# Depthwise-convolution MLP block followed by a windowed four-direction selective scan

A Trainium2 kernel in raw Bass, and a series of changes to it. Each change is traced through the code, then its result is given.

layer0 computes a convolution, layer normalisation, GELU MLP, layer scale and instance normalisation per image and stores the results to `act_d` and `base_d` in DRAM. layer1 takes tiles of 512 tokens (eight 8 × 8 windows) and runs a selective scan over rows and columns, forward and reversed, then gates, projects and adds the result to the base. Each compute engine runs its own `body(b)` of 48 steps per tile, the front end working on tile b + 1 and the back end on tile b - 1. Many of its TensorE results pass through one PSUM tensor, `pp`, whose uses follow the list `PP`: `pp_ready` counts the TensorE writes, `pp_read` counts the reads, and `uses_before` turns a name into a count. The sync queue moves step sizes, C rows, inputs and outputs, ordered by semaphores counting 16 per DMA.

## The inputs

The reference program's inputs, by name, type and shape:

~~~text
x: float32 [32, 96, 56, 56]
L0_conv_conv_w: float32 [96, 1, 7, 7]
L0_conv_conv_b: float32 [96]
L0_conv_ln_g: float32 [96]
L0_conv_ln_b: float32 [96]
L0_conv_w1: float32 [96, 384]
L0_conv_b1: float32 [384]
L0_conv_w2: float32 [384, 96]
L0_conv_b2: float32 [96]
L0_conv_layer_scale: float32 [96, 1, 1]
L1_conv_gamma: float32 [96]
L1_conv_beta: float32 [96]
L1_conv_alpha: float32 []
L1_conv_ln1_g: float32 [96]
L1_conv_ln1_b: float32 [96]
L1_conv_in_proj_w: float32 [96, 384]
L1_conv_conv_w: float32 [192, 1, 3, 3]
L1_conv_conv_b: float32 [192]
L1_conv_x_proj_w: float32 [4, 38, 192]
L1_conv_dt_w: float32 [4, 192, 6]
L1_conv_dt_b: float32 [4, 192]
L1_conv_A_logs: float32 [768, 16]
L1_conv_Ds: float32 [768]
L1_conv_outnorm_g: float32 [192]
L1_conv_outnorm_b: float32 [192]
L1_conv_out_proj_w: float32 [192, 96]
~~~

## The kernel

This version passes the check below. Parts that the changes do not touch are left out, as marked.

~~~python
from contextlib import ExitStack
import concourse.bass as bass
from concourse import mybir
F32 = mybir.dt.float32
F32R = mybir.dt.float32r
ALU = mybir.AluOpType
ACT = mybir.ActivationFunctionType
C = 96
H = W = 56
PIX = H * W
ROWS = 8
RT = ROWS * W
NR = H // ROWS
STEPS = 2 * NR
HID = 4 * C
HC3 = HID // 128
TAPS = 7
HALF = TAPS // 2
PROWS = HALF + 1
PLOW = [0, TAPS - 1]
PCOLS = TAPS + len(PLOW)
XROWS = H + HALF
CS = 8
WPX = CS * CS
NWX = W // CS
WPI = (H // CS) * NWX
TW = 8
TOK = TW * WPX
DN = 2 * C
NS = 16
RK = 6
JB = 64
NJ = DN // JB
JC = 32
NJC = DN // JC
NG = 128 // JC
MG = NS // NG
WPS = TW // 2
STEP = WPS * MG * WPX
TQ = 64
NE = WPX // TQ
PHASE_J = [0, 1, 0, 1, 2, 3, 2, 3, 4, 5, 4, 5]
PHASE_H = [0, 0, 1, 1] * 3
LAST_STEP = [18, 22]
UPP = len(PHASE_J)
SPP = 2 * UPP
UNITS = 2 * UPP
STEPS1 = 2 * SPP
CD = (2, 2, 2, WPS, NG, MG, WPX)
INPUTS = 2 * NE * NG
LNEPS = 1e-5
ROOT_RESET = 2.0 ** 45
A_LEAST = 1e-20
SP_B = (0.28829348, 0.93149294)
SP_P = (0.26548769, 0.45459964)
NSLOT = 6
SCRATCH = 2048
def rev(ap, n):
    return ap[:, n - 1::-1]
def windows(ap):
    return ap.rearrange("p (w i j) -> p w i j", i=CS, j=CS)
def turned(ap):
    return ap.rearrange("p (w i j) -> p w j i", i=CS, j=CS)
def layer0(nc, x, conv_w, conv_b, ln_g, ln_b, w1, b1, w2, b2, layer_scale, gamma, beta, alpha, act_d, base_d):
    NB = x.shape[0]
    ctx = ExitStack()
    with ctx:
        def sb(name, shape, dt=F32):
            return ctx.enter_context(nc.sbuf_tensor(name, shape, dt))
        def ps(name, shape):
            return ctx.enter_context(nc.psum_tensor(name, shape, F32))
        def sem(name):
            return ctx.enter_context(nc.semaphore(name))
# ... lines 74 to 137 left out
        LOADS = (3 * PROWS + 1) * 16
        WLOADS = (3 * PROWS + 3 * HALF * len(PLOW) + 12) * 16
        with nc.Block() as block:
# ... lines 141 to 191 left out
                def store(b, par):
                    cols = bass.ds(b * PIX, PIX)
                    pool.dma_start(act_d[:, cols], acted[:, par, :]).then_inc(stored[par], 16)
                    pool.dma_start(base_d[:, cols], mixed[:, par, :]).then_inc(stored[par], 16)
# ... lines 196 to 241 left out
                def body(i, last=False):
                    for s in range(STEPS):
                        n = i * STEPS + s
                        more = not (last and s == STEPS - 1)
                        pe.wait_ge(xn_done, n + 1)
                        for k in range(HC3):
                            nc.tensor.matmul(hid_p[k][:, 0:RT], w1g[:, 128 * k:128 * k + 128], xn[:],
                                             start=True, stop=True).then_inc(up_done, 1)
                        if more:
                            normalise_1(n + 1)
                        conv_ahead(i, s + 2, 0, last)
                        if more:
                            normalise_2(n + 1)
                        conv_ahead(i, s + 2, 1, last)
                        for k in range(HC3):
                            pe.wait_ge(gelu_done, n * HC3 + k + 1)
                            done = nc.tensor.matmul(out_p[:, 0:RT], w2_s[:, k, :], hid[:, k, :],
                                                    start=k == 0, stop=k == HC3 - 1)
                        done.then_inc(down_done, 1)
                        conv_ahead(i, s + 2, 2, last)
# ... lines 262 to 272 left out
            def _(act):
                act.wait_ge(loaded_w, WLOADS)
                act.wait_ge(consts, 10)
                def squares(n):
                    act.wait_ge(cen_done, n + 1)
                    nc.scalar.activation(sq[:], cen_p[:, 0:RT], ACT.Square).then_inc(sq_done, 1)
                def deviation(n):
                    nc.scalar.preload_act_table_set("natural_log_exp_and_others")
                    act.wait_ge(var_done, n + 1)
                    nc.scalar.activation(lnv[:], var_p[:, 0:RT], ACT.Ln, bias=eps[:, 0:1]).then_inc(lnv_done, 1)
                    act.wait_ge(lnv_done, n + 1)
                    nc.scalar.activation(rstd[:], lnv[:], ACT.Exp, scale=-0.5).then_inc(rstd_done, 1)
                def hidden(n):
                    for k in range(HC3):
                        act.wait_ge(up_done, n * HC3 + k + 1)
                        nc.scalar.activation(hid[:, k, :], hid_p[k][:, 0:RT], ACT.Gelu,
                                             bias=b1g[:, k:k + 1]).then_inc(gelu_done, 1)
                def leave_mlp(n):
                    act.wait_ge(down_done, n + 1)
                    if not (isinstance(n, int) and n == 0):
                        act.wait_ge(mixed_done, n)
                    nc.scalar.activation(mlp[:], out_p[:, 0:RT], ACT.Identity, scale=vec[:, 4:5],
                                         bias=lsb[:, 0:1]).then_inc(mlp_done, 1)
                def finish(i, par):
                    b = i * 2 + par
                    act.wait_ge(mv_done, b + 1)
                    nc.scalar.activation(istd[:, 0:1], mv[:, 1:2], ACT.Ln, bias=eps[:, 0:1]).then_inc(ivar_done, 1)
                    act.wait_ge(ivar_done, b + 1)
                    nc.scalar.activation(istd[:, 1:2], istd[:, 0:1], ACT.Exp, scale=-0.5).then_inc(istd_done, 1)
                    act.wait_ge(scale_done, b + 1)
                    nc.scalar.activation(acted[:, par, :], mixed[:, par, :], ACT.Silu, scale=scale[:, par, 0:1],
                                         bias=scale[:, par, 1:2]).then_inc(acted_done, 1)
                act.wait_ge(w_built, 3)
                act.wait_ge(bias_done, 1)
                def body(i, first=False, last=False):
                    for s in range(STEPS):
                        n = i * STEPS + s
                        hidden(n)
                        if not (last and s == STEPS - 1):
                            squares(n + 1)
                            deviation(n + 1)
                        leave_mlp(n)
                        if s == 0 and not first:
                            finish(i - 1, 1)
                        if s == NR:
                            finish(i, 0)
# ... lines 319 to 327 left out
            def _(dve):
# ... lines 329 to 349 left out
                CUT = 14
# ... lines 351 to 388 left out
                def add_image(i, par, r):
# ... lines 390 to 400 left out
                    if r == NR - 1:
                        b = i * 2 + par
                        last.then_inc(chain, 1)
                        dve.wait_ge(chain, b * 2 + 1)
                        nc.vector.tensor_copy(scale[:, par, 0:1], vec[:, 5:6])
                        nc.vector.bn_aggr(mv[:], stats[:]).then_inc(mv_done, 1)
                def finish(i, par):
                    b = i * 2 + par
                    dve.wait_ge(istd_done, b + 1)
                    nc.vector.tensor_tensor(scale[:, par, 0:1], scale[:, par, 0:1], istd[:, 1:2],
                                            ALU.mult).then_inc(chain, 1)
                    dve.wait_ge(chain, b * 2 + 2)
                    nc.vector.scalar_tensor_tensor(scale[:, par, 1:2], mv[:, 0:1], scale[:, par, 0:1], vec[:, 6:7],
                                                   ALU.mult,
# ... lines 415 to 419 left out
                def body(i, first=False, last=False):
                    for s in range(STEPS):
                        more = s + 2 < STEPS or not last
                        ahead = (i, s + 2) if s + 2 < STEPS else (i + 1, s + 2 - STEPS)
                        if more:
                            conv_below(*ahead, every[:CUT])
                        if not (last and s == STEPS - 1):
                            normalise(i * STEPS + s + 1)
                        if more:
                            conv_below(*ahead, every[CUT:])
                        if not first and s % NR == 0:
                            dve.wait_ge(stored[s // NR], i * 32)
                        add_image(i, s // NR, s % NR)
                        if more:
                            add_below(*ahead)
                        if s == 0 and not first:
                            finish(i - 1, 1)
                        if s == NR:
                            finish(i, 0)
# ... lines 439 to 441 left out
                normalise(0)
                add_below(0, 1)
                body(0, first=True)
                if NB // 2 > 2:
                    with dve.Fori(1, NB // 2 - 1, 1) as i:
                        body(i)
                body(NB // 2 - 1, last=True)
                finish(NB // 2 - 1, 1)
ROW_ONE, ROW_B, ROW_C = RK, 16, 32
N_WLOADS = 4 + 4 + 3 + 1 + 4 * 2 + 2 * 2 * NJ * 5
N_CONSTS = 34 + 128 // TQ
PARTS = [(2 * JB, 0), (JB, 2 * JB)]
PP = [("d01", 0), ("cen", 1), ("m02", 0), ("var", 1), ("s10", 0), ("yf1", -1), ("d02", 0), ("m10", 0),
      ("ymean", -1), ("xin0", 1), ("s11", 0), ("d10", 0), ("m11", 0), ("xin1", 1), ("yvar", -1), ("s12", 0),
      ("d11", 0), ("cv0", 1), ("m12", 0), ("cv1", 1), ("d12", 0), ("xd0", 1), ("s00", 1), ("yout", -1),
      ("m00", 1), ("z0", 1), ("z1", 1), ("s01", 1), ("d00", 1), ("m01", 1), ("xd1", 1), ("yf0", 0), ("s02", 1)]
S_CEN, S_VAR, S_NORM = 1, 3, 5
S_YF, S_YMEAN, S_TAKEN, S_YSQ, S_YVAR, S_SCALED, S_AFFINE, S_GATED, S_YOUT, S_OUT = (
    {46: (0, 0), 6: (-1, 1)}, 9, 11, 12, 18, 20, [21, 22], 24, 34, 36)
S_XIN, S_CONV, S_SILU, S_XD, S_Z = [11, 16], [21, 24], 27, [31, 44], [37, 39]
CHAINS = [(5, 1, 0), (12, 1, 1), (19, 1, 2), (33, 0, 0), (40, 0, 1), (47, 0, 2)]
DUT = {13: (0, 1, 0), 20: (0, 1, 1), 27: (0, 1, 2), 41: (1, 0, 0), 0: (0, 0, 1), 7: (0, 0, 2)}
L_LOG, L_SUM, L_U = 1, 3, 5
S_BT = {10: 1, 35: 0}
BUILD = {19: (0, 0), 20: (0, 2), 21: (0, 1), 22: (0, 3), 24: (1, 0), 25: (1, 2), 26: (1, 1), 27: (1, 3)}
S_YE = [11, 13, 19, 21, 27, 29]
AHEAD, LAG = 4, 5
def layer1(nc, ln_g, ln_b, in_w, conv_w, conv_b, xproj_w, dt_w, dt_b, A_logs, Ds, on_g, on_b, out_w, alpha,
           act_d, base_d, cd, out, NT):
    ctx = ExitStack()
    with ctx:
        def sb(name, shape, dt=F32):
            return ctx.enter_context(nc.sbuf_tensor(name, shape, dt))
        def ps(name, shape):
            return ctx.enter_context(nc.psum_tensor(name, shape, F32))
        def sem(name):
            return ctx.enter_context(nc.semaphore(name))
        ident = sb("ident", [128, 128])
        mask = sb("mask", [128, JC])
        mask_q = sb("mask_q", [128, TQ])
# ... lines 482 to 533 left out
        dlx = nc.dram_tensor("dlx", (2, NJ, 128, TOK), F32, kind="Internal").ap()
# ... lines 535 to 555 left out
        SHIFTS = 9 * 16
        DUPS = NG * 16
        CDS = 2 * 2 * 16
        CCS = NG * 16
        STORES = TW * 16
        def later(t):
            return not (isinstance(t, int) and t == 0)
        def has(t):
            return 0 <= t < NT if isinstance(t, int) else True
        def uses_before(b, name):
            at = [n for n, _ in PP].index(name)
            ahead = sum(off == 1 for _, off in PP)
            if isinstance(b, int) and b <= 0:
                if b < 0:
                    return sum(off == 1 for _, off in PP[:at])
                return ahead + sum(off >= 0 for _, off in PP[:at])
            start = ahead + sum(off >= 0 for _, off in PP)
            if isinstance(b, int) and b == NT - 1:
                return start + (b - 1) * len(PP) + sum(off <= 0 for _, off in PP[:at])
            if isinstance(b, int) and b == NT:
                whole = start + (NT - 2) * len(PP) + sum(off <= 0 for _, off in PP)
                return whole + sum(off < 0 for _, off in PP[:at])
            return b * len(PP) + (start - len(PP) + at)
        def tile_of(b, name):
            return b + dict(PP)[name]
# ... lines 581 to 589 left out
        def block_of(ap, blk):
            return ap[:, 128 * blk:128 * blk + 128]
        def halves(ap):
            return ap.rearrange("p (k x) -> p k x", k=2)
        def by_place(ap):
            return ap.rearrange("p (k q t) -> p q k t", k=2, t=WPX)
        def chain(T, f, j):
            return T * (2 * NJ) + f * NJ + j
        def chains_at(b, p, lag):
            due = []
            for first, f, j in CHAINS:
                T = b + 1 - f - (first + lag) // STEPS1
# ... lines 602 to 604 left out
        def in_order(ap, f):
            return ap if f == 0 else turned(ap)
        with nc.Block() as block:
            @block.sync
            def _(sp):
# ... lines 610 to 645 left out
                def load_act(T):
                    src = act_d[:, bass.ds(T * TOK, TOK)]
                    sp.dma_start(xa[:], src).then_inc(act_in, 16)
                def load_base(b):
                    T = b - 1
                    if has(b + 1):
                        sp.wait_ge(pp_ready, uses_before(b, "cen") + 1)
                    else:
                        sp.wait_ge(stored, T * STORES)
                    src = base_d[:, bass.ds(T * TOK, TOK)]
                    sp.dma_start(res[:], src).then_inc(base_in, 16)
                def store(b):
                    T = b - 1
                    view = out.rearrange("b c (y i) (x j) -> b y x c i j", i=CS, j=CS)
                    places = []
                    for w in range(TW):
                        n = T * TW + w
                        img, rest = n // WPI, n % WPI
                        y, xx = rest // NWX, rest % NWX
                        if isinstance(T, int):
                            places.append(view[img, y, xx])
                        else:
                            places.append(view[bass.ds(img, 1), bass.ds(y, 1), bass.ds(xx, 1)].rearrange(
                                "b y x c i j -> (b y x c) i j"))
                    sp.wait_ge(pp_read, uses_before(b, "yout") + 1)
                    for w, dst in enumerate(places):
                        sp.dma_start(dst, res[:, w * WPX:w * WPX + WPX].rearrange("c (i j) -> c i j", j=CS)
                                     ).then_inc(stored, 16)
                def shift_rows(b):
                    sp.wait_ge(pp_read, uses_before(b, "xin1") + 1)
                    for dy in range(3):
                        a, c = max(0, 1 - dy), CS - max(0, dy - 1)
                        for r in range(3):
                            src = xi[32 * r:32 * r + 32, :, :].rearrange("p m (w x) -> p (m w) x", x=WPX)
                            dst = xs[32 * dy:32 * dy + 32, 2 * r:2 * r + 2, :].rearrange("p m (w x) -> p (m w) x", x=WPX)
                            sp.dma_start(dst[:, :, a * CS:c * CS],
                                         src[:, :, (a + dy - 1) * CS:(c + dy - 1) * CS]).then_inc(shifts, 16)
                def both_halves(T, f, j):
                    c = chain(T, f, j)
                    sp.wait_ge(reset_done, c + 1)
                    sp.dma_start(dlx[f, j], dd[:, 0, :]).then_inc(dl_out, 16)
                    sp.wait_ge(dl_out, c * 16 + 16)
                    for g in range(NG):
                        sp.dma_start(dl[JC * g:JC * g + JC, j, :, :],
                                     dlx[f, j].rearrange("(x c) t -> c x t", c=JC)).then_inc(dl_in[j], 16)
                def c_out(b, f):
                    sp.wait_ge(pp_read, uses_before(b, f"xd{f}") + 1)
                    for h in range(2):
                        top = JB * h + ROW_C
                        for k in range(2):
                            sp.dma_start(cd[f, h].rearrange("s (v k) g m t -> k (g m) (s v) t", k=2)[k],
                                         halves(xd[top:top + NS, f, :])[:, k, :].rearrange("n (q t) -> n q t", t=WPX)
                                         ).then_inc(cd_in[f], 16)
                def c_rows(T, f, h):
                    phase = T * 2 + f
                    if h == 0:
                        sp.wait_ge(cd_in[f], T * CDS + CDS)
                    if later(phase):
                        sp.wait_ge(hc_done, phase * SPP + (LAST_STEP[h] + 2 - SPP))
                    for g in range(NG):
                        src = cd[f, h].rearrange("s w g m t -> g (s w) (m t)")[g]
                        sp.dma_start(cc[JC * g:JC * g + JC, h, :, :].rearrange("p s (w x) -> p (s w) x", w=WPS),
                                     src.unsqueeze(0).broadcast_to([JC, TW, MG * WPX])).then_inc(cc_in[h], 16)
                def body(b):
                    if has(b):
                        c_rows(b, 0, 1)
                    if has(b - 1):
                        load_base(b)
                    if has(b):
                        both_halves(b, 0, 2)
                        both_halves(b, 1, 0)
                    if has(b + 1):
                        shift_rows(b)
                    if has(b):
                        both_halves(b, 1, 1)
                        c_rows(b, 1, 0)
                        c_rows(b, 1, 1)
                        both_halves(b, 1, 2)
                    if has(b + 1):
                        c_out(b, 0)
                        both_halves(b + 1, 0, 0)
                    if has(b - 1):
                        store(b)
                    if has(b + 1):
                        c_rows(b + 1, 0, 0)
                    if has(b + 2):
                        if has(b - 1):
                            sp.wait_ge(stored, b * STORES)
                        else:
                            sp.wait_ge(pp_ready, uses_before(b, "cen") + 1)
                        load_act(b + 2)
                    if has(b + 1):
                        c_out(b, 1)
                        both_halves(b + 1, 0, 1)
                load_act(0)
                body(-1)
                body(0)
                with sp.Fori(1, NT - 2, 1) as b:
                    body(b)
                body(NT - 2)
                body(NT - 1)
                body(NT)
                sp.wait_ge(stored, NT * STORES)
            @block.gpsimd
            def _(pool):
                def fill_diag(dst, base, pattern, fill=1.0):
# ... lines 752 to 767 left out
                for h in range(2):
                    fill_diag(pick_b[:, NS * h:NS * h + NS], -(JB * h + ROW_B), [[-1, NS]]).then_inc(consts, 1)
                    n += 1
                for i in range(4):
# ... lines 772 to 781 left out
                    if i < 2:
                        fill_diag(one_row[:], -(JB * i + ROW_ONE), [[0, 1]]).then_inc(consts, 1)
                        n += 1
                assert n == N_CONSTS
# ... lines 786 to 792 left out
                def step_size(T, f, j):
                    pool.wait_ge(pp_read, summed_by(T, f, j) + 1)
                    if later(chain(T, f, j)):
                        pool.wait_ge(dl_out, chain(T, f, j) * 16)
                    nc.gpsimd.tensor_tensor(dd[:, 0, :], sp_r[:], sp_y[:], ALU.add).then_inc(dl_done, 1)
                def times_u(T, f, j):
# ... lines 799 to 802 left out
                    elif f == 1:
                        pool.wait_ge(pp_ready, turned_by(T, 0, NJ - 1) + 1)
                    elif later(T):
                        pool.wait_ge(pp_ready, turned_by(T - 1, 1, NJ - 1) + 1)
                    if f == 0:
                        nc.gpsimd.tensor_tensor(dd[:, 1, :], dd[:, 0, :], u[:, j, :], ALU.mult).then_inc(hd_done, 1)
                    else:
                        nc.gpsimd.tensor_tensor(windows(dd[:, 1, :]), windows(dd[:, 0, :]), turned(u[:, j, :]),
                                                ALU.mult).then_inc(hd_done, 1)
                def reset(T, f, j):
                    phase = T * 2 + f
                    pool.wait_ge(hd_done, chain(T, f, j) + 1)
                    if later(phase):
                        pool.wait_ge(da_done, phase * (UPP * MG) + (4 * j + 4 - UPP) * MG)
                    nc.gpsimd.tensor_tensor(dd[:, 0, 0::WPX], resets[:], resets[:], ALU.mult).then_inc(reset_done, 1)
                def gate(T):
                    pool.wait_ge(yaff_done, T * 2 + 2)
                    pool.wait_ge(z_done, T + 1)
                    nc.gpsimd.tensor_tensor(yf[:], yf[:], z[:], ALU.mult).then_inc(g_done, 1)
                def body(b):
                    for p in range(STEPS1):
                        if has(b):
                            times_c(b, p)
                        for T, f, j in chains_at(b, p, L_U):
                            step_size(T, f, j)
                            times_u(T, f, j)
                            reset(T, f, j)
                        if p == S_GATED and has(b - 1):
                            gate(b - 1)
# ... lines 832 to 838 left out
            def _(pe):
# ... lines 840 to 874 left out
                def sum_states(T, p):
# ... lines 876 to 878 left out
                    if s == 0 and h == 0 and (later(T) or 6 * f + J > 1):
                        pe.wait_ge(ye_done, T * (2 * NJC) + 6 * f + J - 1)
                    at = 128 * (1 - s if h else s)
                    for m in range(MG):
# ... lines 883 to 887 left out
                    if f == 0 and h == 0 and s == 1:
                        for m in range(MG):
                            its = slice(128 * m, 128 * m + 128)
                            last = nc.tensor.matmul(bank[JC * m:JC * m + JC, its],
                                                    skip_l[:, J // 2, JC * (J % 2):JC * (J % 2) + JC],
                                                    u[0:JB, J // 2, its], start=False, stop=False)
                    last.then_inc(ysum_done, 1)
                def b_columns(T, f):
                    phase = T * 2 + f
# ... lines 897 to 903 left out
                def free_bank(b, name):
                    before = uses_before(b, name)
                    if not (isinstance(before, int) and before == 0):
                        pe.wait_ge(pp_read, before)
                def center_x(b):
                    T = b + 1
                    free_bank(b, "cen")
                    pe.wait_ge(act_in, T * 16 + 16)
                    nc.tensor.matmul(pp[0:C, :], center[:], xa[:], start=True, stop=True).then_inc(pp_ready, 1)
                def var_x(b):
                    free_bank(b, "var")
                    nc.tensor.matmul(pp[0:C, :], mean[:], sq[0:C, :], start=True, stop=True).then_inc(pp_ready, 1)
                def x_in(b, m):
                    free_bank(b, f"xin{m}")
                    nc.tensor.matmul(pp[0:C, :], in_g[:, C * m:C * m + C], xc[:], start=True,
                                     stop=True).then_inc(pp_ready, 1)
                def conv(b, part):
                    T = b + 1
# ... lines 922 to 931 left out
                def x_dbl(b, f):
                    free_bank(b, f"xd{f}")
                    pe.wait_ge(u_done, b + 2)
                    for j in range(NJ):
                        last = nc.tensor.matmul(pp[:], xp_l[0:JB, f, j, :], u[0:JB, j, :], start=j == 0, stop=j == NJ - 1)
# ... lines 937 to 942 left out
                def steps_of(b, f, j):
                    free_bank(b, f"s{f}{j}")
                    nc.tensor.matmul(pp[:], dt_l[:, f, j, :], xd[:, f, :], start=True, stop=True).then_inc(pp_ready, 1)
                def exponent(b, T, f, j):
                    free_bank(b, f"m{f}{j}")
                    pe.wait_ge(sp_act, chain(T, f, j) + 1)
                    for i, part in enumerate((sp_a, sp_w, sp_v)):
                        last = nc.tensor.matmul(pp[:], minus[:, i, :], part[:], start=i == 0, stop=i == 2)
                    last.then_inc(pp_ready, 1)
                def inputs_turned(b, T, f, j):
                    free_bank(b, f"d{f}{j}")
                    pe.wait_ge(hd_done, chain(T, f, j) + 1)
                    for blk in range(4):
                        last = nc.tensor.transpose(pp[:, 128 * blk:128 * blk + 128], block_of(dd[:, 1, :], blk), ident[:])
                    last.then_inc(pp_ready, 1)
                def y_whole(b, T, part):
                    free_bank(b, f"yf{part}")
                    pe.wait_ge(ye_done, T * (2 * NJC) + 10 + 2 * part)
                    for i, J in enumerate((4, 5) if part else (0, 1, 2, 3)):
                        by_column = ye1[:, J - 2 if part else J, :]
                        nc.tensor.matmul(pp[JC * i:JC * i + JC, :], mask[:], ye0[:, J, :], start=True, stop=False)
                        last = nc.tensor.matmul(pp[JC * i:JC * i + JC, :], mask[:], by_column, start=False, stop=True)
                    last.then_inc(pp_ready, 1)
                def y_mean(b):
                    free_bank(b, "ymean")
                    for part, (rows, _) in enumerate(PARTS):
                        last = nc.tensor.matmul(pp[:], mean_y[0:rows, :], yf[0:rows, part, :], start=part == 0, stop=part == 1)
                    last.then_inc(pp_ready, 1)
                def y_var(b):
                    free_bank(b, "yvar")
                    pe.wait_ge(ysq_done, b)
                    for part, (rows, _) in enumerate(PARTS):
                        last = nc.tensor.matmul(pp[:], mean_y[0:rows, :], ye0[0:rows, 4 + part, :], start=part == 0,
                                                stop=part == 1)
                    last.then_inc(pp_ready, 1)
                def y_out(b):
                    free_bank(b, "yout")
                    pe.wait_ge(g_done, b)
                    for part, (rows, _) in enumerate(PARTS):
                        last = nc.tensor.matmul(pp[0:C, :], out_l[0:rows, part, :], yf[0:rows, part, :], start=part == 0,
                                                stop=part == 1)
                    last.then_inc(pp_ready, 1)
                def front(b, p):
                    if has(b + 1):
                        if p == S_CEN:
                            center_x(b)
                        if p == S_VAR:
                            var_x(b)
                        if p in S_XIN:
                            x_in(b, S_XIN.index(p))
                        if p in S_CONV:
                            conv(b, S_CONV.index(p))
                        if p in S_XD:
                            x_dbl(b, S_XD.index(p))
                        if p in S_Z:
                            gate_in(b, S_Z.index(p))
                    if has(b - 1):
                        if p == S_YMEAN:
                            y_mean(b)
                        if p == S_YVAR:
                            y_var(b)
                        if p == S_YOUT:
                            y_out(b)
                    if p in S_YF:
                        back, part = S_YF[p]
                        if has(b + back):
                            y_whole(b, b + back, part)
                    for _, f, j in chains_at(b, p, 0):
                        steps_of(b, f, j)
                    for T, f, j in chains_at(b, p, L_SUM):
                        exponent(b, T, f, j)
                    if p in DUT:
                        ahead, f, j = DUT[p]
                        if has(b + ahead):
                            inputs_turned(b, b + ahead, f, j)
                    if p in S_BT:
                        f = S_BT[p]
                        if has(b + 1 - f):
                            b_columns(b + 1 - f, f)
                def body(b):
                    for p in range(STEPS1):
                        T, q = (b, p + 1) if p < STEPS1 - 1 else (b + 1, 0)
                        done = b if p >= LAG else b - 1
                        if has(T):
                            inputs(T, q, 0)
                        if has(done):
                            sum_states(done, (p - LAG) % STEPS1)
                        if has(T) and NE > 1:
                            first_halves_written(T, q)
                            inputs(T, q, 1)
                        front(b, p)
                body(-1)
                body(0)
                with pe.Fori(1, NT - 1, 1) as b:
                    body(b)
                body(NT - 1)
                body(NT)
            @block.scalar
            def _(act):
                act.wait_ge(wl, N_WLOADS * 16)
                act.wait_ge(consts, N_CONSTS)
                nc.scalar.preload_act_table_set("natural_log_exp_and_others")
                nc.scalar.activation(a_neg[:], a_neg[:], ACT.Exp).then_inc(a_exp_done, 1)
                act.wait_ge(wbias, 1)
                nc.scalar.activation(xbias[:], pp[0:C, 0:2], ACT.Copy).then_inc(wbiased, 1)
                for part, (rows, _) in enumerate(PARTS):
# ... lines 1049 to 1053 left out
                def decays(T, p):
                    f, J, h, slot, s = unit(p)
                    U = p // 2
                    if p % SPP % 8 == 0:
                        act.wait_ge(dl_in[J // 2], (T * 2 + f + 1) * DUPS)
                    if s == 0 and (later(T) or U >= NSLOT):
                        act.wait_ge(ysum_done, (T * UNITS + U - NSLOT) * 2 + 2)
                    k = f + 2 * h
                    for m in (2 * s, 2 * s + 1):
                        nc.scalar.activation(state[:, slot, :, m * WPX:m * WPX + WPX].rearrange(
                            "p (q k) t -> p q k t", k=2), by_place(dl[:, J // 2, 2 * h + J % 2, :]), ACT.Exp,
                                             scale=a_neg[:, k * NJC + J, m:m + 1]).then_inc(da_done, 1)
                def squares(b):
                    act.wait_ge(pp_ready, uses_before(b, "cen") + 1)
                    nc.scalar.activation(xc[:], pp[0:C, :], ACT.Copy)
                    nc.scalar.activation(sq[0:C, :], pp[0:C, :], ACT.Square).then_inc(pp_read, 1)
                def x_scale(b):
                    act.wait_ge(pp_ready, uses_before(b, "var") + 1)
                    nc.scalar.activation(sq[0:C, :], pp[0:C, :], ACT.Ln, bias=eps1[0:C, 0:1]).then_inc(ln_done, 1)
                    act.wait_ge(ln_done, b + 2)
                    nc.scalar.activation(pp[0:C, :], sq[0:C, :], ACT.Exp, scale=-0.5).then_inc(rs_done, 1)
                def x_in(b, m):
                    act.wait_ge(pp_ready, uses_before(b, f"xin{m}") + 1)
                    nc.scalar.activation(xi[0:C, m, :], pp[0:C, :], ACT.Identity, bias=xbias[:, m:m + 1]).then_inc(pp_read, 1)
                def conv_out(b, part):
                    act.wait_ge(pp_ready, uses_before(b, f"cv{part}") + 1)
                    js = (0, 1) if part == 0 else (2,)
                    for i, j in enumerate(js):
                        rows = slice(JB * i, JB * i + JB)
                        nc.scalar.activation(pre[0:JB, j, :], pp[rows, :], ACT.Identity, bias=cbias[rows, part:part + 1])
                        last = nc.scalar.activation(pre[JB:128, j, :], rev(pp[rows, :], TOK), ACT.Identity,
                                                    bias=cbias[rows, part:part + 1])
                    last.then_inc(pp_read, 1)
                def conv_silu(b):
                    act.wait_ge(pp_read, uses_before(b, "cv1") + 1)
                    if has(b) and later(b + 1):
                        act.wait_ge(hd_done, chain(b, 1, NJ - 1) + 1)
                        act.wait_ge(ysum_done, (b * UNITS + PHASE_J.index(NJC - 1)) * 2 + 2)
                    nc.scalar.activation(u[:], pre, ACT.Silu).then_inc(u_done, 1)
                def gate_silu(b):
                    act.wait_ge(pp_read, uses_before(b - 1, "z1") + 1)
                    if later(b):
                        act.wait_ge(g_done, b)
                    nc.scalar.activation(z[:], zi[:], ACT.Silu).then_inc(z_done, 1)
                def xd_out(b, f):
                    act.wait_ge(pp_ready, uses_before(b, f"xd{f}") + 1)
                    if later(b + 1):
                        act.wait_ge(cd_in[f], (b + 1) * CDS)
                    for h in range(2):
                        rows = slice(JB * h, JB * h + JB)
                        src = rev(pp[rows, :], TOK) if h else pp[rows, :]
# ... lines 1105 to 1108 left out
                def gate_in(b, part):
                    rows, _ = PARTS[part]
                    act.wait_ge(pp_ready, uses_before(b, f"z{part}") + 1)
                    nc.scalar.activation(zi[0:rows, part, :], pp[0:rows, :], ACT.Identity,
                                         bias=zbias[0:rows, part:part + 1]).then_inc(pp_read, 1)
                def softplus(b, f, j):
                    c = chain(b + 1 - f, f, j)
# ... lines 1116 to 1123 left out
                def logarithms(T, f, j):
                    act.wait_ge(sp_exp, chain(T, f, j) + 1)
                    nc.scalar.activation(sp_w[:], sp_y[:], ACT.Ln, scale=SP_B[0], bias=ones[:, 0:1])
                    nc.scalar.activation(sp_v[:], sp_y[:], ACT.Ln, scale=SP_B[1], bias=ones[:, 0:1]).then_inc(sp_act, 1)
                def small_part(b, T, f, j):
                    act.wait_ge(pp_ready, uses_before(b, f"m{f}{j}") + 1)
# ... lines 1130 to 1136 left out
                def y_bank(T, f, J):
                    act.wait_ge(ysum_done, T * STEPS1 + SPP * f + 2 * (UPP - PHASE_J[::-1].index(J)))
                    if f == 1 and J == 0 and has(T + 1):
                        act.wait_ge(shifts, (T + 2) * SHIFTS)
                    if f == 0:
                        nc.scalar.activation(ye0[:, J, :], yb[J % 2][:], ACT.Copy).then_inc(ye_done, 1)
                    else:
                        nc.scalar.activation(windows(ye1[:, J if J < 4 else J - 2, :]), turned(yb[J % 2][:]),
                                             ACT.Copy).then_inc(ye_done, 1)
                def y_whole(b, part):
                    rows, _ = PARTS[part]
                    act.wait_ge(pp_ready, uses_before(b, f"yf{part}") + 1)
                    nc.scalar.activation(yf[0:rows, part, :], pp[0:rows, :], ACT.Copy).then_inc(pp_read, 1)
                def y_squares(b):
                    act.wait_ge(pp_read, uses_before(b, "ymean") + 1)
                    nc.scalar.activation(ye0[:, 4:6, :], yf[:], ACT.Square).then_inc(ysq_done, 1)
                def y_scale(b):
                    act.wait_ge(pp_ready, uses_before(b, "yvar") + 1)
                    nc.scalar.activation(sq[:], pp[:], ACT.Ln, bias=eps1[:, 0:1]).then_inc(yln_done, 1)
                    act.wait_ge(yln_done, b)
                    nc.scalar.activation(pp[:], sq[:], ACT.Exp, scale=-0.5).then_inc(yrs_done, 1)
                def y_affine(b, part):
                    rows, _ = PARTS[part]
                    act.wait_ge(pp_read, uses_before(b, "yvar") + 1)
                    nc.scalar.activation(yf[0:rows, part, :], yf[0:rows, part, :], ACT.Identity,
                                         scale=og[0:rows, part:part + 1], bias=ob[0:rows, part:part + 1]).then_inc(yaff_done, 1)
                def body(b):
                    for p in range(STEPS1):
# ... lines 1165 to 1195 left out
                        for f in range(2):
                            for J, due in enumerate(S_YE):
                                T = b - (due + SPP * f) // STEPS1
                                if (due + SPP * f) % STEPS1 == p and has(T):
                                    y_bank(T, f, J)
                        for T, f, j in chains_at(b, p, L_LOG):
                            logarithms(T, f, j)
                        if has(b - 1):
                            if p == S_YSQ:
                                y_squares(b)
                            if p in S_AFFINE:
                                y_affine(b, S_AFFINE.index(p))
                        if p == S_SILU:
                            if has(b + 1):
                                conv_silu(b)
                            if has(b):
                                gate_silu(b)
                            nc.scalar.preload_act_table_set("natural_log_exp_and_others")
                body(-1)
                body(0)
                with act.Fori(1, NT - 1, 1) as b:
                    body(b)
                body(NT - 1)
                body(NT)
            @block.vector
            def _(dve):
                dve.wait_ge(wl, N_WLOADS * 16)
                dve.wait_ge(consts, N_CONSTS)
                nc.vector.tensor_scalar(in_g[:], in_l, lng[:, 0:1], None, ALU.mult)
# ... lines 1225 to 1229 left out
                nc.vector.tensor_tensor(skip_l[:], ident[0:JB, 0:JB].unsqueeze(1).broadcast_to([JB, NJ, JB]),
                                        dsum[:].unsqueeze(2).broadcast_to([JB, NJ, JB]), ALU.mult).then_inc(wfold, 1)
                dve.wait_ge(a_exp_done, 1)
                nc.vector.tensor_scalar(a_neg[:], a_neg[:], A_LEAST, -1.0, ALU.max, ALU.mult).then_inc(a_built, 1)
# ... lines 1234 to 1242 left out
                def scan(b, p):
                    _, _, _, slot, s = unit(p)
                    if s == 0:
                        dve.wait_ge(da_done, (b * UNITS + p // 2 + 1) * MG)
                    dve.wait_ge(dbu_ready, (b * STEPS1 + p + 1) * INPUTS)
                    its = state[:, slot, WPS * s:WPS * s + WPS, :].rearrange("p w x -> p (w x)")
# ... lines 1249 to 1252 left out
                def take_mean(b):
                    dve.wait_ge(pp_ready, uses_before(b, "ymean") + 1)
                    for part, (rows, _) in enumerate(PARTS):
                        last = nc.vector.tensor_tensor(yf[0:rows, part, :], yf[0:rows, part, :], pp[0:rows, :], ALU.subtract)
# ... lines 1257 to 1262 left out
                def output(b):
                    dve.wait_ge(pp_ready, uses_before(b, "yout") + 1)
                    dve.wait_ge(base_in, b * 16)
                    nc.vector.scalar_tensor_tensor(res[:], pp[0:C, :], alp[:, 0:1], res[:], ALU.mult,
                                                   ALU.add).then_inc(pp_read, 1)
                def body(b):
                    for p in range(STEPS1):
                        for first, f in ((0, 1), (SPP, 0), (-SPP, 1)):
                            if p - first in BUILD:
                                T = b + 1 if first == SPP else b
                                if first < 0:
                                    f = 0
                                if has(T):
                                    diagonals(T, f, *BUILD[p - first])
                        if has(b + 1) and p == S_NORM:
                            normalise(b)
                        if has(b - 1):
                            if p == S_TAKEN:
                                take_mean(b)
                            if p == S_SCALED:
                                scale_y(b)
                            if p == S_OUT:
                                output(b)
                        if has(b):
                            scan(b, p)
# ... lines 1288 to 1296 left out
def program(nc, ap, out):
    NB = out.shape[0]
    act_d = nc.dram_tensor("act_d", (C, NB * PIX), F32, kind="Internal").ap()
    base_d = nc.dram_tensor("base_d", (C, NB * PIX), F32, kind="Internal").ap()
# ... lines 1301 to 1303 left out
    cd = nc.dram_tensor("cd", CD, F32, kind="Internal").ap()
    layer1(nc, *[ap["L1_conv_" + n] for n in _L1], alpha, act_d, base_d, cd, out, NB * PIX // TOK)
def kernel(**inputs):
# ... lines 1307 to 1311 left out
    for name, value in inputs.items():
# ... lines 1313 to 1316 left out
        ap[name] = nc.dram_tensor("in_" + name, a.shape, mybir.dt.from_np(a.dtype), kind="ExternalInput").ap()
    out = nc.dram_tensor("out_0", arrays["in_x"].shape, F32, kind="ExternalOutput").ap()
# ... lines 1319 to 1321 left out
~~~

## The check

Each version is built for the chip and then run in the instruction-level simulator with its race detector on. The run must end, and the outputs must be finite and agree with the reference within bounds. A version can fail by a data race (a PSUM bank conflict among them), a semaphore race, a deadlock, NaN or inf, wrong values, a read of memory that it has not written, or a refusal by the build. The simulator fills memory that was never written with NaN and refuses most reads of bytes that still belong to an earlier tile.

## Change 1, to the kernel above

~~~diff
--- before.py
+++ after.py
@@ -726,8 +726,6 @@
                         both_halves(b + 1, 0, 0)
                     if has(b - 1):
                         store(b)
-                    if has(b + 1):
-                        c_rows(b + 1, 0, 0)
                     if has(b + 2):
                         if has(b - 1):
                             sp.wait_ge(stored, b * STORES)
@@ -735,6 +733,7 @@
                             sp.wait_ge(pp_ready, uses_before(b, "cen") + 1)
                         load_act(b + 2)
                     if has(b + 1):
+                        c_rows(b + 1, 0, 0)
                         c_out(b, 1)
                         both_halves(b + 1, 0, 1)
                 load_act(0)
~~~

The change moves the call c_rows(b + 1, 0, 0) on the sync queue from before load_act(b + 2) and its wait to after them, just ahead of c_out(b, 1). Two things are to be checked: whether the wait ahead of load_act(b + 2) can be met without the cc rows now queued behind it, and whether the cc_in[0] and cd_in[0] counts still match the order of the DMAs.

For b ≥ 1 the wait is `sp.wait_ge(stored, b * STORES)`, with STORES = 8 × 16 = 128. The calls `store(1)` to `store(b)` issue 8 DMAs of 16 each, and all stand ahead of it, as they stood ahead of the cc rows. In body(-1) the wait is `pp_ready` 1, which `center_x(-1)` gives after `load_act(0)`. In body(0) it is 18: the 16 uses of PE body(-1), d01 and cen. d01 needs `hd_done` 2 from Pool body(-1), and so `dl_out` 16 from `both_halves(0, 0, 0)`, also ahead. The rows left behind belong to tile 1. `xa` is free as well: storing tile b - 1 follows y_out(b), issued after center_x(b), and matmuls complete in program order (the Trainium skill, TensorE page).

The h = 0 calls keep their order, because `c_rows(b, 1, 0)` stands above both the old place and the new. Each adds 4 × 16 = 64 to `cc_in[0]` in its old turn. `c_out(b, 0)` is still above: b + 2 calls of 64 equal the awaited (b + 1) × 64 + 64. The `hc_done` wait moves with the call, so the overwritten rows stay guarded.

Verdict: it passes the check.

Result: the version passed the check.

## Change 2, to the kernel above

~~~diff
--- before.py
+++ after.py
@@ -451,18 +451,18 @@
 N_WLOADS = 4 + 4 + 3 + 1 + 4 * 2 + 2 * 2 * NJ * 5
 N_CONSTS = 34 + 128 // TQ
 PARTS = [(2 * JB, 0), (JB, 2 * JB)]
-PP = [("d01", 0), ("cen", 1), ("m02", 0), ("var", 1), ("s10", 0), ("yf1", -1), ("d02", 0), ("m10", 0),
-      ("ymean", -1), ("xin0", 1), ("s11", 0), ("d10", 0), ("m11", 0), ("xin1", 1), ("yvar", -1), ("s12", 0),
-      ("d11", 0), ("cv0", 1), ("m12", 0), ("cv1", 1), ("d12", 0), ("xd0", 1), ("s00", 1), ("yout", -1),
-      ("m00", 1), ("z0", 1), ("z1", 1), ("s01", 1), ("d00", 1), ("m01", 1), ("xd1", 1), ("yf0", 0), ("s02", 1)]
-S_CEN, S_VAR, S_NORM = 1, 3, 5
+PP = [("d01", 0), ("m02", 0), ("cen", 1), ("var", 1), ("s10", 0), ("d02", 0), ("m10", 0), ("xin0", 1),
+      ("s11", 0), ("d10", 0), ("xin1", 1), ("m11", 0), ("yf1", -1), ("s12", 0), ("d11", 0), ("cv0", 1),
+      ("m12", 0), ("ymean", -1), ("cv1", 1), ("d12", 0), ("yvar", -1), ("xd0", 1), ("s00", 1), ("m00", 1),
+      ("yout", -1), ("s01", 1), ("d00", 1), ("z0", 1), ("m01", 1), ("xd1", 1), ("z1", 1), ("s02", 1), ("yf0", 0)]
+S_CEN, S_VAR, S_NORM = 2, 3, 5
 S_YF, S_YMEAN, S_TAKEN, S_YSQ, S_YVAR, S_SCALED, S_AFFINE, S_GATED, S_YOUT, S_OUT = (
-    {46: (0, 0), 6: (-1, 1)}, 9, 11, 12, 18, 20, [21, 22], 24, 34, 36)
-S_XIN, S_CONV, S_SILU, S_XD, S_Z = [11, 16], [21, 24], 27, [31, 44], [37, 39]
-CHAINS = [(5, 1, 0), (12, 1, 1), (19, 1, 2), (33, 0, 0), (40, 0, 1), (47, 0, 2)]
-DUT = {13: (0, 1, 0), 20: (0, 1, 1), 27: (0, 1, 2), 41: (1, 0, 0), 0: (0, 0, 1), 7: (0, 0, 2)}
+    {47: (0, 0), 16: (-1, 1)}, 22, 24, 25, 27, 29, [30, 31], 33, 36, 38)
+S_XIN, S_CONV, S_SILU, S_XD, S_Z = [9, 13], [20, 24], 26, [30, 43], [41, 44]
+CHAINS = [(4, 1, 0), (11, 1, 1), (18, 1, 2), (32, 0, 0), (39, 0, 1), (46, 0, 2)]
+DUT = {12: (0, 1, 0), 19: (0, 1, 1), 26: (0, 1, 2), 40: (1, 0, 0), 0: (0, 0, 1), 6: (0, 0, 2)}
 L_LOG, L_SUM, L_U = 1, 3, 5
-S_BT = {10: 1, 35: 0}
+S_BT = {8: 1, 34: 0}
 BUILD = {19: (0, 0), 20: (0, 2), 21: (0, 1), 22: (0, 3), 24: (1, 0), 25: (1, 2), 26: (1, 1), 27: (1, 3)}
 S_YE = [11, 13, 19, 21, 27, 29]
 AHEAD, LAG = 4, 5
@@ -735,6 +735,7 @@
                             sp.wait_ge(pp_ready, uses_before(b, "cen") + 1)
                         load_act(b + 2)
                     if has(b + 1):
+                        c_rows(b + 1, 0, 0)
                         c_out(b, 1)
                         both_halves(b + 1, 0, 1)
                 load_act(0)
~~~

The change renumbers many layer1 steps, reorders PP to go with them, and adds a call c_rows(b + 1, 0, 0) after load_act(b + 2) while the earlier call stays. Two things are to be checked: whether the cc_in[0] counts and the cc rows match their readers with both calls issued, and whether gate_silu's wait on g_done at S_SILU can be met with y_affine and gate at their new steps.

In body(-1) the first `c_rows(0, 0, 0)` waits for `cd_in[0]` 64. Its phase is 0, so `later(phase)` is False and `hc_done` is not awaited. It issues four DMAs into `cc[JC * g:JC * g + JC, h, :, :]` with h = 0, adding 64 to `cc_in[0]`. Then `load_act(1)` waits for `pp_ready` 1, which concerns only center_x. The second `c_rows(0, 0, 0)` repeats the `cd_in[0]` wait, already met, and writes the same four regions; `c_rows` never waits for `cc_in[0]`. Both sets run on SP's queue, where a later DMA may write before an earlier one has finished (the Trainium skill, DMA page). The second write of cc is unordered after the first: a data race. Both copy the same source, but `cc_in[0]` now reaches 128 before `c_rows(0, 1, 0)` has added its 64.

The steps hold a second fault. In ACT body(1), `gate_silu(1)` at step 26 waits for `g_done` 1. `gate(0)`, Pool step 33, waits for `yaff_done` 2. Those increments come from `y_affine` at ACT steps 30 and 31, queued behind gate_silu(1). That circle is a deadlock in body(1); the race in body(-1) is met first.

Verdict: it fails with a data race.

Result: the version failed with a data race.

~~~text
RaceCondition: Single-core race (core 0)
WRITE(cc) without proper synchronization with prior op WRITE(cc) that updates cc_in0 to 16, but this WRITE only waited on cc_in0 >= 0. Both are SDMA packets (numbered per (queue, engine) ring, over the whole run, in the order their producers registered them): prior is packets on HWDGE queue of SP (qSPDynamicHW) engines 0,1,2,3,4,5,6,7,8,9,10,11,12,13,14,15 (#515 on engine 0); current is packets on HWDGE queue of SP (qSPDynamicHW) engines 0,1,2,3,4,5,6,7,8,9,10,11,12,13,14,15 (#520 on engine 0): same ring (engine 0), but no packet from #515 up to (not including) #520 carries DMB or WB, and a bi [cut]
[cut]
~~~

## Change 3, to the kernel above

~~~diff
--- before.py
+++ after.py
@@ -466,6 +466,7 @@
 BUILD = {19: (0, 0), 20: (0, 2), 21: (0, 1), 22: (0, 3), 24: (1, 0), 25: (1, 2), 26: (1, 1), 27: (1, 3)}
 S_YE = [11, 13, 19, 21, 27, 29]
 AHEAD, LAG = 4, 5
+TURNS = 8
 def layer1(nc, ln_g, ln_b, in_w, conv_w, conv_b, xproj_w, dt_w, dt_b, A_logs, Ds, on_g, on_b, out_w, alpha,
            act_d, base_d, cd, out, NT):
     ctx = ExitStack()
@@ -723,11 +724,10 @@
                         both_halves(b, 1, 2)
                     if has(b + 1):
                         c_out(b, 0)
-                        both_halves(b + 1, 0, 0)
                     if has(b - 1):
                         store(b)
                     if has(b + 1):
-                        c_rows(b + 1, 0, 0)
+                        both_halves(b + 1, 0, 0)
                     if has(b + 2):
                         if has(b - 1):
                             sp.wait_ge(stored, b * STORES)
@@ -735,8 +735,9 @@
                             sp.wait_ge(pp_ready, uses_before(b, "cen") + 1)
                         load_act(b + 2)
                     if has(b + 1):
+                        c_rows(b + 1, 0, 0)
+                        both_halves(b + 1, 0, 1)
                         c_out(b, 1)
-                        both_halves(b + 1, 0, 1)
                 load_act(0)
                 body(-1)
                 body(0)
@@ -1033,7 +1034,12 @@
                         front(b, p)
                 body(-1)
                 body(0)
-                with pe.Fori(1, NT - 1, 1) as b:
+                rounds = (NT - 2) // TURNS
+                if rounds > 1:
+                    with pe.Fori(0, rounds, 1) as i:
+                        for turn in range(TURNS):
+                            body(i * TURNS + 1 + turn)
+                for b in range(1 + (rounds * TURNS if rounds > 1 else 0), NT - 1):
                     body(b)
                 body(NT - 1)
                 body(NT)
~~~

The change reorders the sync queue's store(b) and its both_halves, c_rows and c_out calls for tile b + 1, and runs the PE's middle bodies in a loop of TURNS bodies each. Two things are to be checked: whether each wait on the sync queue can be met without a DMA queued behind it, and whether the PE runs body once for every b from 1 to NT - 2.

`store(b)` waits for yout's read: gate at Pool step 24, y_out at PE step 34, output at DVE step 36, and load_base(b) above. The chain that `both_halves(b + 1, 0, 0)` sends is made at Pool step 33 + 5 = 38, and `step_size(b + 1, 0, 1)` awaits its `dl_out` at step 45, all later. `load_act(b + 2)` needs stores already issued, or `pp_ready` 1 in body(-1) and 18 in body(0), whose d01 uses chains of Pool body(-1). `c_rows(b + 1, 0, 0)` needs `c_out(b, 0)` above and `hc_done` 48b + 44; tile b's six chains were all sent above. `both_halves(b + 1, 0, 1)` needs Pool step 45, hence the earlier both_halves, ahead. `c_out(b, 1)`, now last, serves `c_rows(b + 1, 1, 0)` in the next body. No wait needs a DMA behind it.

The loop's `i * TURNS + 1 + turn` gives 1 to 8 × rounds in order, and the Python range continues to NT - 2. With NT = 49, for example, rounds = 47 // 8 = 5: 1 to 40, then 41 to 47. With rounds ≤ 1 the range starts at 1. Register and integer b both reach `return b * len(PP) + (start - len(PP) + at)`, so the counts agree.

Verdict: it passes the check.

Result: the version passed the check.

## Change 4, to the kernel above

~~~diff
--- before.py
+++ after.py
@@ -451,21 +451,23 @@
 N_WLOADS = 4 + 4 + 3 + 1 + 4 * 2 + 2 * 2 * NJ * 5
 N_CONSTS = 34 + 128 // TQ
 PARTS = [(2 * JB, 0), (JB, 2 * JB)]
-PP = [("d01", 0), ("cen", 1), ("m02", 0), ("var", 1), ("s10", 0), ("yf1", -1), ("d02", 0), ("m10", 0),
-      ("ymean", -1), ("xin0", 1), ("s11", 0), ("d10", 0), ("m11", 0), ("xin1", 1), ("yvar", -1), ("s12", 0),
-      ("d11", 0), ("cv0", 1), ("m12", 0), ("cv1", 1), ("d12", 0), ("xd0", 1), ("s00", 1), ("yout", -1),
-      ("m00", 1), ("z0", 1), ("z1", 1), ("s01", 1), ("d00", 1), ("m01", 1), ("xd1", 1), ("yf0", 0), ("s02", 1)]
+PP = [("d01", 0), ("cen", 1), ("m02", 0), ("var", 1), ("s10", 0), ("d02", 0), ("m10", 0), ("xin0", 1),
+      ("s11", 0), ("d10", 0), ("m11", 0), ("xin1", 1), ("yf1", -1), ("s12", 0), ("d11", 0), ("cv0", 1),
+      ("m12", 0), ("cv1", 1), ("ymean", -1), ("d12", 0), ("yvar", -1), ("xd0", 1), ("s00", 1), ("m00", 1),
+      ("yout", -1), ("s01", 1), ("d00", 1), ("z0", 1), ("m01", 1), ("xd1", 1), ("z1", 1), ("yf0", 0), ("s02", 1)]
 S_CEN, S_VAR, S_NORM = 1, 3, 5
 S_YF, S_YMEAN, S_TAKEN, S_YSQ, S_YVAR, S_SCALED, S_AFFINE, S_GATED, S_YOUT, S_OUT = (
-    {46: (0, 0), 6: (-1, 1)}, 9, 11, 12, 18, 20, [21, 22], 24, 34, 36)
-S_XIN, S_CONV, S_SILU, S_XD, S_Z = [11, 16], [21, 24], 27, [31, 44], [37, 39]
+    {46: (0, 0), 18: (-1, 1)}, 25, 27, 28, 30, 32, [33, 34], 35, 38, 40)
+S_XIN, S_CONV, S_SILU, S_XD, S_Z = [11, 16], [21, 24], 27, [32, 44], [42, 45]
 CHAINS = [(5, 1, 0), (12, 1, 1), (19, 1, 2), (33, 0, 0), (40, 0, 1), (47, 0, 2)]
 DUT = {13: (0, 1, 0), 20: (0, 1, 1), 27: (0, 1, 2), 41: (1, 0, 0), 0: (0, 0, 1), 7: (0, 0, 2)}
 L_LOG, L_SUM, L_U = 1, 3, 5
+S_ZSILU = 37
 S_BT = {10: 1, 35: 0}
 BUILD = {19: (0, 0), 20: (0, 2), 21: (0, 1), 22: (0, 3), 24: (1, 0), 25: (1, 2), 26: (1, 1), 27: (1, 3)}
 S_YE = [11, 13, 19, 21, 27, 29]
 AHEAD, LAG = 4, 5
+TURNS = 8
 def layer1(nc, ln_g, ln_b, in_w, conv_w, conv_b, xproj_w, dt_w, dt_b, A_logs, Ds, on_g, on_b, out_w, alpha,
            act_d, base_d, cd, out, NT):
     ctx = ExitStack()
@@ -972,7 +974,7 @@
                     free_bank(b, "yvar")
                     pe.wait_ge(ysq_done, b)
                     for part, (rows, _) in enumerate(PARTS):
-                        last = nc.tensor.matmul(pp[:], mean_y[0:rows, :], ye0[0:rows, 4 + part, :], start=part == 0,
+                        last = nc.tensor.matmul(pp[:], mean_y[0:rows, :], ye1[0:rows, 2 + part, :], start=part == 0,
                                                 stop=part == 1)
                     last.then_inc(pp_ready, 1)
                 def y_out(b):
@@ -1078,18 +1080,18 @@
                 def conv_out(b, part):
                     act.wait_ge(pp_ready, uses_before(b, f"cv{part}") + 1)
                     js = (0, 1) if part == 0 else (2,)
+                    if has(b) and later(b + 1):
+                        act.wait_ge(hd_done, chain(b, 1, js[-1]) + 1)
+                        act.wait_ge(ysum_done, (b * UNITS + PHASE_J.index(2 * js[-1] + 1)) * 2 + 2)
                     for i, j in enumerate(js):
                         rows = slice(JB * i, JB * i + JB)
-                        nc.scalar.activation(pre[0:JB, j, :], pp[rows, :], ACT.Identity, bias=cbias[rows, part:part + 1])
-                        last = nc.scalar.activation(pre[JB:128, j, :], rev(pp[rows, :], TOK), ACT.Identity,
+                        nc.scalar.activation(u[0:JB, j, :], pp[rows, :], ACT.Identity, bias=cbias[rows, part:part + 1])
+                        last = nc.scalar.activation(u[JB:128, j, :], rev(pp[rows, :], TOK), ACT.Identity,
                                                     bias=cbias[rows, part:part + 1])
                     last.then_inc(pp_read, 1)
                 def conv_silu(b):
                     act.wait_ge(pp_read, uses_before(b, "cv1") + 1)
-                    if has(b) and later(b + 1):
-                        act.wait_ge(hd_done, chain(b, 1, NJ - 1) + 1)
-                        act.wait_ge(ysum_done, (b * UNITS + PHASE_J.index(NJC - 1)) * 2 + 2)
-                    nc.scalar.activation(u[:], pre, ACT.Silu).then_inc(u_done, 1)
+                    nc.scalar.activation(u[:], u[:], ACT.Silu).then_inc(u_done, 1)
                 def gate_silu(b):
                     act.wait_ge(pp_read, uses_before(b - 1, "z1") + 1)
                     if later(b):
@@ -1149,7 +1151,9 @@
                     nc.scalar.activation(yf[0:rows, part, :], pp[0:rows, :], ACT.Copy).then_inc(pp_read, 1)
                 def y_squares(b):
                     act.wait_ge(pp_read, uses_before(b, "ymean") + 1)
-                    nc.scalar.activation(ye0[:, 4:6, :], yf[:], ACT.Square).then_inc(ysq_done, 1)
+                    if has(b + 1):
+                        act.wait_ge(u_done, b + 2)
+                    nc.scalar.activation(ye1[:, 2:4, :], yf[:], ACT.Square).then_inc(ysq_done, 1)
                 def y_scale(b):
                     act.wait_ge(pp_ready, uses_before(b, "yvar") + 1)
                     nc.scalar.activation(sq[:], pp[:], ACT.Ln, bias=eps1[:, 0:1]).then_inc(yln_done, 1)
@@ -1208,8 +1212,9 @@
                         if p == S_SILU:
                             if has(b + 1):
                                 conv_silu(b)
-                            if has(b):
-                                gate_silu(b)
+                            nc.scalar.preload_act_table_set("natural_log_exp_and_others")
+                        if p == S_ZSILU and has(b):
+                            gate_silu(b)
                             nc.scalar.preload_act_table_set("natural_log_exp_and_others")
                 body(-1)
                 body(0)
~~~

The change has conv_out write u directly and conv_silu work in place, moves the y stages, z and gate_silu to later steps, and puts the y squares in ye1[:, 2:4]. Two things are to be checked: whether conv_out's waits on hd_done and ysum_done cover every reader of the u slices it overwrites, and whether ye1[:, 2:4] is free from y_squares until y_var has read it.

`conv_out(b, part)` overwrites tile b's u. On Pool, `times_u` reads `u[:, j, :]` and adds one to `hd_done` per chain, in chain order; the waits are 6b + 5 for js = (0, 1) and 6b + 6 for (2,), covering both directions of the slots written. On the PE, sum_states reads `u[0:JB, J // 2, its]` at f = 0, h = 0, s = 1. PHASE_J.index gives units 5 and 9, both with PHASE_H 0, so `ysum_done` 48b + 12 and 48b + 20 mean that J up to 3 and up to 5 are finished. `x_dbl` read tile b's u in body(b - 1), before the cv matmul that conv_out awaits, and matmuls complete in program order (the Trainium skill, TensorE page). `conv_silu` waits for cv1's `pp_read` before working in place.

`ye1[:, 2:4]` is last read by yf1 at PE step 18; y_squares waits for ymean, later in PP. `y_var`, step 30, waits for `ysq_done`. The next writer, y_bank with f = 1, J = 2, waits for `ysum_done` 48b + 24 + 14, the PE's step 42, behind y_var. gate_silu at step 37 follows y_affine at 33 and 34, so its `g_done` can arrive.

Verdict: it passes the check.

Result: the version passed the check.

## Change 5, on top of change 4

~~~diff
--- before.py
+++ after.py
@@ -1035,7 +1035,12 @@
                         front(b, p)
                 body(-1)
                 body(0)
-                with pe.Fori(1, NT - 1, 1) as b:
+                rounds = (NT - 2) // TURNS
+                if rounds > 1:
+                    with pe.Fori(0, rounds, 1) as i:
+                        for turn in range(TURNS):
+                            body(i * TURNS + 1 + turn)
+                for b in range(1 + (rounds * TURNS if rounds > 1 else 0), NT - 1):
                     body(b)
                 body(NT - 1)
                 body(NT)
@@ -1080,18 +1085,18 @@
                 def conv_out(b, part):
                     act.wait_ge(pp_ready, uses_before(b, f"cv{part}") + 1)
                     js = (0, 1) if part == 0 else (2,)
-                    if has(b) and later(b + 1):
-                        act.wait_ge(hd_done, chain(b, 1, js[-1]) + 1)
-                        act.wait_ge(ysum_done, (b * UNITS + PHASE_J.index(2 * js[-1] + 1)) * 2 + 2)
                     for i, j in enumerate(js):
                         rows = slice(JB * i, JB * i + JB)
-                        nc.scalar.activation(u[0:JB, j, :], pp[rows, :], ACT.Identity, bias=cbias[rows, part:part + 1])
-                        last = nc.scalar.activation(u[JB:128, j, :], rev(pp[rows, :], TOK), ACT.Identity,
+                        nc.scalar.activation(pre[0:JB, j, :], pp[rows, :], ACT.Identity, bias=cbias[rows, part:part + 1])
+                        last = nc.scalar.activation(pre[JB:128, j, :], rev(pp[rows, :], TOK), ACT.Identity,
                                                     bias=cbias[rows, part:part + 1])
                     last.then_inc(pp_read, 1)
                 def conv_silu(b):
                     act.wait_ge(pp_read, uses_before(b, "cv1") + 1)
-                    nc.scalar.activation(u[:], u[:], ACT.Silu).then_inc(u_done, 1)
+                    if has(b) and later(b + 1):
+                        act.wait_ge(hd_done, chain(b, 1, NJ - 1) + 1)
+                        act.wait_ge(ysum_done, (b * UNITS + PHASE_J.index(NJC - 1)) * 2 + 2)
+                    nc.scalar.activation(u[:], pre, ACT.Silu).then_inc(u_done, 1)
                 def gate_silu(b):
                     act.wait_ge(pp_read, uses_before(b - 1, "z1") + 1)
                     if later(b):
~~~

The change returns conv_out to writing pre, with the hd_done and ysum_done waits back in conv_silu, and runs the PE's middle bodies in a loop of TURNS bodies each. Two things are to be checked: whether the bytes of pre hold only its own data from conv_out to conv_silu's read, given the uses of ye1[:, 2:4], and whether the PE runs each middle b once, in order.

`conv_out` writes `pre` at the cv0 and cv1 uses. Before that, `ye1[:, 2:4]` holds banks J = 4 and 5 of tile b - 1, read by yf1 at PE step 18. cv0 stands three places after yf1 in PP, and conv_out waits for its `pp_ready`; matmuls complete in program order, so yf1 has read ye1 by then. After it, `y_squares` waits for `u_done` b + 2, and `conv_silu(b)`, counted from b = -1, is the call that brings it there. The next y_bank write with f = 1, J = 0 waits for `ysum_done` 48b + 30, the PE's step 34, behind `x_dbl` at step 32, which waits for the same `u_done`. Whatever bytes of ye1 are shared, the Silu has read them first. In the printed lines u itself is written only in conv_silu, for b ≥ 0 after `hd_done` 6b + 6 and `ysum_done` 48b + 20, the last reads of tile b's three slots.

On the PE, `i * TURNS + 1 + turn` counts 1 to 8 × rounds, and the range goes on to NT - 2. NT = 49 gives rounds = 5: 1 to 40, then 41 to 47. With rounds ≤ 1 the range covers 1 to NT - 2 alone. Register and integer b share the last return of `uses_before`.

Verdict: it passes the check.

Result: the version passed the check.
